# A change to a kernel

A Trainium2 kernel in raw Bass. Each change is traced through the code before it is run; then its result is given, and at the end why.

## The inputs

The reference program's inputs, by name, type and shape:

~~~text
x: float32 [8, 128, 128]
ctx_1024: float32 [8, 120, 128]
mask_BxSxS2_bf0: bool [8, 128, 120]
L0_attn_ln_g: float32 [128]
L0_attn_ln_b: float32 [128]
L0_attn_w_qkvb: float32 [128, 512]
L0_attn_b_qkvb: float32 [512]
L0_attn_w_out: float32 [128, 128]
L0_attn_b_out: float32 [128]
L0_xattn_Wq: float32 [128, 1024]
L0_xattn_Wk: float32 [128, 1024]
L0_xattn_Wv: float32 [128, 1024]
L0_xattn_Wr: float32 [128, 1024]
L0_xattn_ub_w: float32 [64]
L0_xattn_vb_w: float32 [64]
L0_xattn_head_w: float32 [128, 16]
L0_xattn_Wo: float32 [1024, 128]
L0_xattn_ln_g: float32 [128]
L0_xattn_ln_b: float32 [128]
L0_ffn_Wg: float32 [128, 8]
L0_ffn_W1: float32 [8, 128, 176]
L0_ffn_W2: float32 [8, 128, 176]
L0_ffn_W3: float32 [8, 176, 128]
L0_ffn_Ws1: float32 [128, 352]
L0_ffn_Ws2: float32 [128, 352]
L0_ffn_Ws3: float32 [352, 128]
~~~

## The kernel

This version passes the check below. Parts that the changes do not touch are left out, as marked.

~~~python
import concourse.bass as bass
from concourse import mybir
from contextlib import ExitStack
B, T, C = 8, 128, 128
NH, DH = 16, 8
CH = 32
NC = T // CH
J = 120
XH, DK = 16, 64
PAIRS = XH // 2
GB = 4
NG = B // GB
GT = GB * T
EXP, HID = 8, 176
REST = HID - 128
SHID = 352
HCH = EXP + EXP // 2 + 3
BANK = 512
LN_EPS = 1e-5
NORM_EPS = 1e-6
SCALE = float(C) ** -0.5
NEG = -2.0 ** 60
def layer(nc, x, ctxT, mask, w_qkvb, w_out, cols, rows, consts, Wq, Wk, Wv, WrT, Wo, head_w, rot_tab,
# ... lines 24 to 27 left out
    ALU = mybir.AluOpType
    ACT = mybir.ActivationFunctionType
    AX = mybir.AxisListType.X
    ctx = ExitStack()
    with ctx:
        def sb(name, shape, dt=fp32):
            return ctx.enter_context(nc.sbuf_tensor(name, shape, dt))
        def sem(name):
            return ctx.enter_context(nc.semaphore(name))
        hk = sb("hk", [128, PAIRS, B, J])
        hv = sb("hv", [J, B, XH * DK])
# ... lines 39 to 45 left out
        ident = sb("ident", [128, 128])
        same_head = sb("same_head", [128, 128])
# ... lines 48 to 54 left out
        small = sb("small", [128, 16])
        relb = sb("relb", [128, XH])
        st = sb("st", [128, B, 6])
        mv = sb("mv", [128, B, 2])
        rs = sb("rs", [128, B])
        var = sb("var", [128, B])
        neg_half = sb("neg_half", [128, B])
        nmax = sb("nmax", [128, XH * B])
        rsum = sb("rsum", [128, XH * B])
        gate = sb("gate", [128, B, XH])
        rden = sb("rden", [128, 2, GB])
        rt = sb("rt", [128, 12, GB, EXP])
        pw = sb("pw", [128, B, EXP])
        REGION = 26624
        region = sb("region", [128, REGION])
        at = [0]
        def cut(*shape, p=128):
            n = 1
            for s in shape:
                n *= s
            assert at[0] + n <= REGION, at[0] + n
            a = region[0:p, at[0]:at[0] + n]
            at[0] += n
            names = "abcd"[:len(shape)]
            if len(shape) == 1:
                return a
            return a.rearrange(f"p ({' '.join(names)}) -> p {' '.join(names)}",
                               **dict(zip(names, shape)))
        kx = cut(2, CH, B, DH + 1)
        mx = cut(2, CH, B, DH + 1)
        qx = cut(2, CH, B, DH)
        hist = cut(CH, B, DH + 1)
# ... lines 87 to 90 left out
        vT = cut(B * T)
        beta = cut(B * T)
        sel = cut(DH, 128)
        wqkvb_s = cut(4 * C)
        wout_s = cut(C)
        Wk_s = cut(XH * DK)
        Wv_s = cut(XH * DK)
        ctxT_s = cut(B, J)
        sq = z.rearrange("p b t -> p (b t)")
        attT = sq
        kk = xn.rearrange("p b t -> p (b t)")
        gT = kk
        at[0] = 0
        hqu = cut(4, GT)
        wsw = cut(2, GT)
        wrot = cut(4, GT)
# ... lines 107 to 115 left out
        fT = sb("fT", [128, B * T])
        terms = sb("terms", [128, 2, B, 2 * DH + 2])
        upd = sb("upd", [128, 2, B])
        ps = ctx.enter_context(nc.psum_tensor("ps", [128, 8, BANK], fp32))
        ld = {n: sem("ld_" + n) for n in
              ["x0", "x1", "cols", "rows", "ident", "same", "sel", "wqkvb", "wout", "ctx", "Wk", "Wv", "Wq",
               "Wr", "Wo", "tail", "mask", "moe"]}
# ... lines 123 to 126 left out
        zT_ps = sem("zT_ps")
        nT_ready = sem("nT_ready")
        k_ps = sem("k_ps")
        kT_ready = sem("kT_ready")
        sq_ready = sem("sq_ready")
        norm_ps = sem("norm_ps")
        norm_ready = sem("norm_ready")
        small_ready = sem("small_ready")
        beta_ps = sem("beta_ps")
        beta_ready = sem("beta_ready")
        v_ps = sem("v_ps")
        v_ready = sem("v_ready")
        q_ps = sem("q_ps")
# ... lines 140 to 143 left out
        values_ready = sem("values_ready")
        spread_ps = sem("spread_ps")
        spread_ev = sem("spread_ev")
        kx_ready = sem("kx_ready")
        scan_step = sem("scan_step")
        scan_done = sem("scan_done")
        att_ps = sem("att_ps")
        att_ev = sem("att_ev")
        ctxp_ps = sem("ctxp_ps")
        ctxp_ev = sem("ctxp_ev")
# ... lines 154 to 192 left out
        down_used = sem("down_used")
        stored = sem("stored")
        vec = sem("vec")
        pool_own = sem("pool_own")
        CTX_UNITS = [("k", g, p) for g in range(NG) for p in range(PAIRS)] + \
                    [("v", b, h) for b in range(B) for h in range(2)]
        CTX_SPLIT = 16
        NU = NG * XH
        NP = NU // 2
        TURNED, SCORES, SCALED, TURN, VALUES, LAST = 1, 2, 3, 4, 5, 6
        STEPS = NU + LAST
        HALF = XH - 1 + LAST
        POST_AT = {HALF + 1: (0, 1), HALF + 2: (2,), HALF + 3: (3, 4), HALF + 4: (5, 6), HALF + 5: (7, 8),
                   HALF + 6: (9,), HALF + 7: (10,)}
        Z3_AT = HALF + 8
        ROUTE_AT = Z3_AT + 1
        UP_FROM = max(NU, Z3_AT + 1)
        UP_EARLY = STEPS - UP_FROM
        S_BANK, W_BANK, HQ_BANK, PT_BANK, O_BANK, Y_BANK, MISC = 0, 2, 3, 4, 5, 6, 7
        def up_bank(u):
            return 2 if u < 3 or u % 2 == 0 else 0
        def expert(m, e):
            return 2 * e + m - 1
        block = ctx.enter_context(nc.Block())
        @block.sync
        def _(sp):
            for h in range(2):
                sp.dma_start(xs[:, h * GB:(h + 1) * GB, :],
                             x[h * GB:(h + 1) * GB, :, :].rearrange("b t c -> t b c")).then_inc(ld[f"x{h}"], 16)
            sp.dma_start(ident[:, :], consts[:, 0:128]).then_inc(ld["ident"], 16)
            sp.dma_start(wqkvb_s, w_qkvb).then_inc(ld["wqkvb"], 16)
            sp.dma_start(same_head[:, :], consts[:, 128:256]).then_inc(ld["same"], 16)
            sp.dma_start(sel.rearrange("p a b -> p (a b)"), consts[:, 256:256 + DH * 128]).then_inc(ld["sel"], 16)
            sp.dma_start(rows_s[:, :, :].rearrange("p a c -> p (a c)"),
                         rows.rearrange("a c -> (a c)").partition_broadcast(128)).then_inc(ld["rows"], 16)
            sp.dma_start(WrT_s[:, :, :], WrT).then_inc(ld["Wr"], 16)
            sp.dma_start(ctxT_s, ctxT).then_inc(ld["ctx"], 16)
            sp.dma_start(Wk_s, Wk).then_inc(ld["Wk"], 16)
            sp.dma_start(Wv_s, Wv).then_inc(ld["Wv"], 16)
            sp.dma_start(wout_s, w_out).then_inc(ld["wout"], 16)
            sp.dma_start(mask_s[:, :, :], mask).then_inc(ld["mask"], 16)
            sp.dma_start(Wq_s[:, :], Wq).then_inc(ld["Wq"], 16)
            sp.dma_start(turn_s[:, :], rot_tab).then_inc(ld["tail"], 16)
            sp.dma_start(hw_s[:, :], head_w).then_inc(ld["tail"], 16)
            sp.dma_start(Wg_s[:, :], Wg).then_inc(ld["tail"], 16)
            sp.dma_start(Wo_s[:, :, :], Wo).then_inc(ld["Wo"], 16)
            sp.wait_ge(x2_ps, NG)
            sp.dma_start(W1_s, W1).then_inc(ld["moe"], 16)
            sp.dma_start(W2_s, W2).then_inc(ld["moe"], 16)
            sp.dma_start(W3_s, W3).then_inc(ld["moe"], 16)
            for b in range(B):
                sp.wait_ge(down_used, 3 * (b + 1))
                sp.dma_start(out[b, :, :], y3[:, b, :]).then_inc(stored, 16)
            sp.wait_ge(stored, 16 * B)
        @block.gpsimd
        def _(pool):
            nc.gpsimd.memset(neg_half[:, :], -0.5).then_inc(pool_own, 1)
            pool.wait_ge(pool_own, 1)
            def inverse_roots(i, g):
                pool.wait_ge(var_ready, i + 1)
                nc.gpsimd.tensor_tensor(rs[:, g * GB:(g + 1) * GB], var[:, g * GB:(g + 1) * GB],
                                        neg_half[:, 0:GB], ALU.pow).then_inc(rs_ready, 1)
            for i in range(4):
                inverse_roots(i, i % 2)
            pool.wait_ge(xn_ready, B)
            nc.gpsimd.tensor_tensor(xs[:, :, :], xs[:, :, :], xn, ALU.add).then_inc(pool_own, 1)
            pool.wait_ge(pool_own, 2)
            pool.wait_ge(z_ready, B)
            pool.wait_ge(kT_ready, 2)
            kv = kT.rearrange("p (b t) -> p b t", b=B)
            kkv = kk.rearrange("p (b t) -> p b t", b=B)
            nc.gpsimd.memset(kkv[:, :, T - 1:T], 0.0).then_inc(kk_ready, 1)
            nc.gpsimd.tensor_tensor(kkv[:, :, 0:T - 1], kv[:, :, 0:T - 1], kv[:, :, 1:T],
                                    ALU.mult).then_inc(kk_ready, 1)
            pool.wait_ge(ld["rows"], 16)
            nc.gpsimd.tensor_tensor(xs[:, :, :], xs[:, :, :],
                                    rows_s[:, 0:1, :].to_broadcast([128, B, C]), ALU.add).then_inc(base_ready, 1)
            pool.wait_ge(ld["mask"], 16)
            nc.gpsimd.tensor_scalar(maskadd[:, :, :], mask_s[:, :, :], NEG, None, ALU.mult).then_inc(mask_ready, 1)
            for i in range(4, 6):
                inverse_roots(i, i % 2)
            for k in range(NU):
                pool.wait_ge(w_sines, k + 1)
                pool.wait_ge(w_cosines, k + 1)
                nc.gpsimd.tensor_tensor(wrot[:, k % 4, :], wrot[:, k % 4, :], wsw[:, k % 2, :],
                                        ALU.add).then_inc(w_ready, 1)
                for stage in POST_AT.get(k, ()):
                    if stage in (2, 9):
                        inverse_roots(6 + stage // 9, 0)
            for i in range(8, 10):
                inverse_roots(i, 1)
        @block.scalar
        def _(act):
            act.dma_start(cols_s[:, :], cols).then_inc(ld["cols"], 16)
            act.wait_ge(ld["cols"], 16)
            for h in range(2):
                act.wait_ge(zT_ps, h + 1)
                nc.scalar.activation(nT[:, h * GT:(h + 1) * GT], ps[:, h, :], ACT.Identity,
                                     scale=cols_s[:, 0:1], bias=cols_s[:, 1:2]).then_inc(nT_ready, 1)
            for h in range(2):
                act.wait_ge(k_ps, h + 1)
                nc.scalar.activation(sq[:, h * GT:(h + 1) * GT], ps[:, 2 + h, :], ACT.Square,
                                     bias=cols_s[:, 3:4]).then_inc(sq_ready, 1)
                nc.scalar.activation(kT[:, h * GT:(h + 1) * GT], ps[:, 2 + h, :], ACT.Identity,
                                     bias=cols_s[:, 3:4]).then_inc(kT_ready, 1)
            for h in range(2):
                act.wait_ge(norm_ps, h + 1)
                nc.scalar.activation(sq[:, h * GT:(h + 1) * GT], ps[:, 4 + h, :], ACT.Sqrt).then_inc(norm_ready, 1)
            def spread_out(dst, c, u):
                act.wait_ge(spread_ps, 4 * c + u + 1)
                for s in range(2):
                    j = 4 * (u % 2) + 2 * s
                    ins = nc.scalar.activation(
                        dst[:, c % 2, :, :, j:j + 2].rearrange("p t b j -> p j b t"),
                        ps[:, 2 * (u % 2) + s, :].rearrange("p (j b t) -> p j b t", j=2, b=B), ACT.Copy)
                return ins.then_inc(spread_ev, 1)
            def last_column(dst, src, c):
                return nc.scalar.activation(dst[:, c % 2, :, :, DH].rearrange("p t b -> p b t"),
                                            src.rearrange("p (b t) -> p b t", b=B)[:, :, c * CH:(c + 1) * CH],
                                            ACT.Copy)
            def chunk_out(c):
                if c >= 2:
                    act.wait_ge(scan_done, c - 1)
                spread_out(kx, c, 0)
                spread_out(kx, c, 1)
                last_column(kx, gT, c)
                last_column(mx, vT, c).then_inc(kx_ready, 1)
                if c >= 2:
                    act.wait_ge(att_ps, c - 1)
                spread_out(qx, c, 2)
                spread_out(qx, c, 3)
            def ctx_out(i):
                kind, a, h = CTX_UNITS[i]
                act.wait_ge(ctxp_ps, i + 1)
                if kind == "k":
                    nc.scalar.activation(hk[:, h, a * GB:(a + 1) * GB, :],
                                         ps[:, 4 + i % 3, 0:GB * J].rearrange("p (b j) -> p b j", b=GB),
                                         ACT.Copy).then_inc(ctxp_ev, 1)
                else:
                    nc.scalar.activation(hv[:, a, h * BANK:(h + 1) * BANK], ps[0:J, 4 + i % 3, :],
                                         ACT.Copy).then_inc(ctxp_ev, 1)
            def att_out(c):
                act.wait_ge(att_ps, c + 1)
                nc.scalar.activation(attT.rearrange("p (b t) -> p b t", b=B)[:, :, c * CH:(c + 1) * CH],
                                     ps[:, 7, (c % 2) * 256:(c % 2) * 256 + 256]
                                     .rearrange("p (b t) -> p b t", b=B), ACT.Copy).then_inc(att_ev, 1)
            spread_out(kx, 0, 0)
            act.wait_ge(small_ready, 1)
            for h in range(2):
                act.wait_ge(beta_ps, h + 1)
                nc.scalar.activation(beta[:, h * GT:(h + 1) * GT], ps[:, 6 + h, :], ACT.Tanh,
                                     bias=small[:, 0:1], scale=0.5).then_inc(beta_ready, 1)
            spread_out(kx, 0, 1)
            for h in range(2):
# ... lines 347 to 350 left out
            last_column(kx, gT, 0)
            act.wait_ge(values_ready, 1)
            last_column(mx, vT, 0).then_inc(kx_ready, 1)
            for h in range(2):
                act.wait_ge(q_ps, h + 1)
                nc.scalar.activation(qT[:, h * GT:(h + 1) * GT], ps[:, 6 + h, :], ACT.Identity,
                                     bias=cols_s[:, 2:3]).then_inc(q_ready, 1)
            spread_out(qx, 0, 2)
            spread_out(qx, 0, 3)
            act.wait_ge(relb_ps, 1)
            for r in range(2):
                nc.scalar.activation(relb[:, r:XH:2], ps[:, 6 + r, r:XH:2], ACT.Copy).then_inc(relb_ready, 1)
            chunk_out(1)
            for i in range(CTX_SPLIT):
                ctx_out(i)
            att_out(0)
            chunk_out(2)
            for i in range(CTX_SPLIT, len(CTX_UNITS)):
                ctx_out(i)
            att_out(1)
            chunk_out(3)
            att_out(2)
            att_out(3)
            def queries_out(g):
                act.wait_ge(qnT_ps, g + 1)
                nc.scalar.activation(qT[:, g * GT:(g + 1) * GT], ps[:, MISC if g else W_BANK, :],
                                     ACT.Copy).then_inc(qT_ready, 1)
            def hq_out(pair):
                act.wait_ge(hq_ps, pair + 1)
                if pair >= 4:
                    act.wait_ge(s_ps, 2 * (pair - 4) + 2)
                nc.scalar.activation(hqu[:, pair % 4, :], ps[:, HQ_BANK, :], ACT.Identity,
                                     scale=SCALE, bias=small[:, 1:2]).then_inc(hq_ev, 1)
# ... lines 384 to 401 left out
            def outputs_out(pair):
                act.wait_ge(o_ps, 2 * pair + 2)
                if pair >= 2:
                    act.wait_ge(y_ps, pair - 1)
                nc.scalar.activation(oT[:, pair % 2, :, :], ps[:, O_BANK, :].rearrange("p (b i) -> p b i", b=GB),
                                     ACT.Copy).then_inc(oT_ready, 1)
            def z3_out(g):
                act.wait_ge(z3T_ps, g + 1)
                nc.scalar.activation(qT[:, g * GT:(g + 1) * GT], ps[:, MISC, :], ACT.Copy).then_inc(z3T_ready, 1)
            def gate_act(g, i):
                u = g * HCH + i
                act.wait_ge(up_ps, u + 1)
                if u >= 4:
                    act.wait_ge(hid_ready, u - 3)
                nc.scalar.activation(gact[:, u % 4, :], ps[:, up_bank(u), :], ACT.Silu).then_inc(act_ready, 1)
            def route_exponentials(g):
                act.wait_ge(route_sub, g + 1)
                nc.scalar.activation(rt[:, 2, :, :], rt[:, 1, :, :], ACT.Exp).then_inc(route_exp, 1)
            nc.scalar.activation(ident_b[:, :], ident[:, :], ACT.Copy).then_inc(identb_ready, 1)
            queries_out(0)
            hq_out(0)
# ... lines 423 to 450 left out
        def _(dve):
            count = [0]
            norms = [0]
            def own(ins):
                ins.then_inc(vec, 1)
                count[0] += 1
            def settle():
                dve.wait_ge(vec, count[0])
            def stats(src, b0, b1):
                for b in range(b0, b1):
                    own(nc.vector.bn_stats(st[:, b, :], src[:, b, :]))
            def aggregate(b0, b1):
                settle()
                for b in range(b0, b1):
                    own(nc.vector.bn_aggr(mv[:, b, :], st[:, b, :]))
            def variance(b0, b1):
                settle()
                nc.vector.tensor_scalar(var[:, b0:b1], mv[:, b0:b1, 1], LN_EPS, None, ALU.add).then_inc(var_ready, 1)
                norms[0] += 1
            def normalise(dst, src, b0, b1, n, ready=None):
                dve.wait_ge(rs_ready, n)
                for b in range(b0, b1):
                    ins = nc.vector.tensor_scalar(dst[:, b, :], src[:, b, :], mv[:, b, 0:1], rs[:, b:b + 1],
                                                  ALU.subtract, ALU.mult)
                    if ready is None:
                        own(ins)
                    else:
                        ins.then_inc(ready, 1)
# ... lines 479 to 491 left out
            for h in range(2):
                normalise(xn, xs, h * GB, (h + 1) * GB, h + 1, xn_ready)
                dve.wait_ge(xn_ready, (h + 1) * GB)
                stats(xn, h * GB, (h + 1) * GB)
                aggregate(h * GB, (h + 1) * GB)
                variance(h * GB, (h + 1) * GB)
            nc.vector.tensor_scalar(small[:, 3:4], small[:, 2:3], SCALE, None, ALU.mult).then_inc(small_ready, 1)
            for h in range(2):
                normalise(z, xn, h * GB, (h + 1) * GB, h + 3, z_ready)
            dve.wait_ge(norm_ready, 2)
            own(nc.vector.tensor_scalar(sq, sq, NORM_EPS, None, ALU.max))
            settle()
            own(nc.vector.reciprocal(sq, sq))
            dve.wait_ge(beta_ready, 2)
            own(nc.vector.tensor_scalar(beta, beta, 0.5, 0.5, ALU.mult, ALU.add))
            settle()
            own(nc.vector.tensor_tensor(beta, beta, sq, ALU.mult))
            settle()
            own(nc.vector.scalar_tensor_tensor(fT[:, :], beta, -1.0, sq, ALU.mult, ALU.mult))
            settle()
            fv = fT[:, :].rearrange("p (b t) -> p b t", b=B)
            gv = gT.rearrange("p (b t) -> p b t", b=B)
            dve.wait_ge(kk_ps, 2)
            own(nc.vector.memset(gv[:, :, T - 1:T], 0.0))
            for h in range(2):
                nc.vector.tensor_tensor(gv[:, h * GB:(h + 1) * GB, 0:T - 1],
                                        ps[:, 4 + h, :].rearrange("p (b t) -> p b t", b=GB)[:, :, 0:T - 1],
                                        fv[:, h * GB:(h + 1) * GB, 1:T], ALU.mult).then_inc(share_ready, 1)
            dve.wait_ge(v_ready, 2)
            settle()
            nc.vector.tensor_tensor(vT, vT, beta, ALU.mult).then_inc(values_ready, 1)
            def reads(c):
                dve.wait_ge(kx_ready, c + 1)
                ft = fT[:, :].rearrange("p (b t) -> p t b", b=B)[:, c * CH:(c + 1) * CH, :]
                own(nc.vector.tensor_tensor(mx[:, c % 2, :, :, 0:DH], kx[:, c % 2, :, :, 0:DH],
                                            ft.unsqueeze(3).to_broadcast([128, CH, B, DH]), ALU.mult))
                settle()
            def read_state(t, prev):
                return nc.vector.tensor_tensor(terms[:, (t - 1) % 2, :, DH + 1:], hist[:, prev % CH, :, :],
                                               mx[:, (t // CH) % 2, t % CH, :, :], ALU.mult)
            def update(t):
                return nc.vector.tensor_reduce(upd[:, t % 2, :], terms[:, (t - 1) % 2, :, DH:], AX, ALU.add)
            reads(0)
            own(read_state(0, -1))
            settle()
            update(0).then_inc(scan_step, 1)
            for t in range(T):
                c, s = t // CH, t % CH
                done = 1 + 4 * t
                if s == CH - 1 and t < T - 1:
                    reads(c + 1)
                dve.wait_ge(scan_step, done)
                nc.vector.tensor_tensor(terms[:, t % 2, :, 0:DH + 1], kx[:, c % 2, s, :, :],
                                        upd[:, t % 2, :].unsqueeze(2).to_broadcast([128, B, DH + 1]),
                                        ALU.mult).then_inc(scan_step, 1)
                if t < T - 1:
                    read_state(t + 1, t - 1).then_inc(scan_step, 1)
                dve.wait_ge(scan_step, done + 1)
                nc.vector.tensor_tensor(hist[:, t % CH, :, 0:DH], hist[:, (t - 1) % CH, :, 0:DH],
                                        terms[:, t % 2, :, 0:DH], ALU.add).then_inc(scan_step, 1)
                if t < T - 1:
                    dve.wait_ge(scan_step, done + 2)
                    update(t + 1).then_inc(scan_step, 1)
                if s == CH - 1:
                    dve.wait_ge(scan_step, done + (3 if t < T - 1 else 2))
                    dve.wait_ge(spread_ev, 4 * c + 4)
                    nc.vector.tensor_tensor(qx[:, c % 2, :, :, :], hist[:, :, :, 0:DH], qx[:, c % 2, :, :, :],
                                            ALU.mult).then_inc(scan_done, 1)
            dve.wait_ge(base_ready, 1)
            for g in range(NG):
                b0, b1 = g * GB, (g + 1) * GB
                dve.wait_ge(x2_ps, g + 1)
                own(nc.vector.tensor_tensor(xs[:, b0:b1, :], xs[:, b0:b1, :],
                                            ps[:, g, :].rearrange("p (b c) -> p b c", b=GB), ALU.add))
# ... lines 566 to 571 left out
            def maximum(k):
                dve.wait_ge(s_ps, k + 1)
                nc.vector.tensor_reduce(nmax[:, GB * k:GB * k + GB],
                                        ps[:, S_BANK + k % 2, 0:GB * J].rearrange("p (b j) -> p b j", b=GB),
                                        AX, ALU.max, negate=True).then_inc(max_ready, 1)
            def denominators(k):
                dve.wait_ge(p_ready, k + 1)
                own(nc.vector.reciprocal(rden[:, k % 2, :], rsum[:, GB * k:GB * k + GB]))
            def gate_over_denominator(k):
                g, n = k // XH, k % XH
                settle()
                own(nc.vector.tensor_tensor(rden[:, k % 2, :], rden[:, k % 2, :],
                                            gate[:, g * GB:(g + 1) * GB, n], ALU.mult))
            def scale_rows(k):
                settle()
                nc.vector.tensor_tensor(pbuf[:, k % 4, :, :], pbuf[:, k % 4, :, :],
                                        rden[:, k % 2, :].unsqueeze(2).to_broadcast([128, GB, J]),
                                        ALU.mult).then_inc(p_scaled, 1)
            def table(i):
                return turn_s[:, i * T:(i + 1) * T].unsqueeze(1).to_broadcast([128, GB, T])
            def sines(k):
                n = k % XH
                dve.wait_ge(w_swapped, k + 1)
                if k >= 4:
                    dve.wait_ge(s_ps, k - 3)
                nc.vector.scalar_tensor_tensor(wrot[:, k % 4, :].rearrange("p (b i) -> p b i", b=GB),
                                               ps[:, W_BANK, :].rearrange("p (b i) -> p b i", b=GB),
                                               relb[:, n:n + 1], table(0), ALU.add, ALU.mult).then_inc(w_sines, 1)
            def cosines(k):
                v = wsw[:, k % 2, :].rearrange("p (b i) -> p b i", b=GB)
                nc.vector.tensor_tensor(v, v, table(1), ALU.mult).then_inc(w_cosines, 1)
            def turned_out(k):
                dve.wait_ge(pT_ps, k + 1)
                if k >= 4:
                    dve.wait_ge(o_ps, k - 3)
                nc.vector.tensor_copy(pT[:, k % 4, :, :], ps[0:J, PT_BANK, :].rearrange("p (b i) -> p b i", b=GB)
                                      ).then_inc(pT_ready, 1)
# ... lines 609 to 639 left out
            POST = 11
            def logits(g):
                dve.wait_ge(route_ps, g + 1)
                nc.vector.tensor_copy(rt[:, 0, :, :], ps[:, MISC, 0:GB * EXP].rearrange("p (b e) -> p b e", b=GB)
                                      ).then_inc(logits_ready, 1)
# ... lines 645 to 684 left out
            ROUTE = 13
            def hidden(g, i):
                u = g * HCH + i
                dve.wait_ge(act_ready, u + 1)
                if i == 0 and g:
                    dve.wait_ge(down_ps, g * GB * 3)
                nc.vector.tensor_tensor(hid[:, i, :], gact[:, u % 4, :], ps[:, up_bank(u) + 1, :],
                                        ALU.mult).then_inc(hid_ready, 1)
            def experts_sum(b):
                for m in range(3):
                    u = b * 3 + m
                    bank = 4 + u % 3
                    dve.wait_ge(down_ps, u + 1)
                    if m == 0:
                        nc.vector.tensor_tensor(y3[:, b, :], ps[:, bank, 0:C], xs[:, b, :],
                                                ALU.add).then_inc(down_used, 1)
                        continue
                    if m == 1:
                        dve.wait_ge(down_used, u)
                    for e in range(4):
                        ex = expert(m, e)
                        if e or m == 2:
                            settle()
                            dve.wait_ge(down_used, u)
                        ins = nc.vector.scalar_tensor_tensor(
                            y3[:, b, :], ps[:, bank, e * C:(e + 1) * C], pw[:, b, ex:ex + 1],
                            y3[:, b, :], ALU.mult, ALU.add)
                        if e == 3:
                            ins.then_inc(down_used, 1)
                        else:
                            own(ins)
            def attended(g):
                b0, b1 = g * GB, (g + 1) * GB
                dve.wait_ge(y_ps, (g + 1) * PAIRS)
                nc.vector.tensor_tensor(qn[:, b0:b1, :], qn[:, b0:b1, :],
                                        ps[:, Y_BANK, :].rearrange("p (b c) -> p b c", b=GB),
                                        ALU.add).then_inc(y_ready, 1)
            dve.wait_ge(ld["tail"], 48)
            dve.wait_ge(relb_ready, 2)
# ... lines 724 to 767 left out
                if i < ROUTE:
                    route(1, i)
            for b in range(GB, B):
                experts_sum(b)
        @block.tensor
        def _(pe):
            pe.wait_ge(ld["ident"], 16)
            for b in range(B):
                pe.wait_ge(z_ready, b + 1)
                ins = nc.tensor.transpose(ps[:, b // GB, (b % GB) * T:(b % GB + 1) * T], z[:, b, :], ident[:, :])
                if b % GB == GB - 1:
                    ins.then_inc(zT_ps, 1)
            pe.wait_ge(ld["wqkvb"], 16)
            def project(m, bank, done):
                for h in range(2):
                    pe.wait_ge(nT_ready, h + 1)
                    nc.tensor.matmul(ps[:, bank + h, :], wqkvb_s[:, m * C:(m + 1) * C], nT[:, h * GT:(h + 1) * GT],
                                     start=True, stop=True).then_inc(done, 1)
            def spread(c, u):
                src = kT if u < 2 else qT[:, :]
                for j in range(4):
                    ins = nc.tensor.matmul(
                        ps[:, 2 * (u % 2) + j // 2, (j % 2) * 256:(j % 2) * 256 + 256],
                        sel[:, 4 * (u % 2) + j, :],
                        src.rearrange("p (b t) -> p b t", b=B)[:, :, c * CH:(c + 1) * CH],
                        start=True, stop=True)
                ins.then_inc(spread_ps, 1)
            def spread_chunk(c):
                for u in range(4):
                    pe.wait_ge(spread_ev, 4 * c + u - 1)
                    spread(c, u)
            def head_sums(src, ready, bank, done):
                for h in range(2):
                    pe.wait_ge(ready, h + 1)
                    nc.tensor.matmul(ps[:, bank + h, :], same_head[:, :], src[:, h * GT:(h + 1) * GT],
                                     start=True, stop=True).then_inc(done, 1)
            project(1, 2, k_ps)
            pe.wait_ge(ld["same"], 16)
            head_sums(sq, sq_ready, 4, norm_ps)
            project(3, 6, beta_ps)
            pe.wait_ge(ld["sel"], 16)
            pe.wait_ge(kT_ready, 2)
            spread(0, 0)
            spread(0, 1)
            pe.wait_ge(norm_ready, 2)
            pe.wait_ge(kk_ready, 2)
            head_sums(kk, kk_ready, 4, kk_ps)
            pe.wait_ge(spread_ev, 1)
            project(2, 0, v_ps)
            pe.wait_ge(beta_ready, 2)
            project(0, 6, q_ps)
            pe.wait_ge(v_ready, 2)
            pe.wait_ge(q_ready, 2)
            spread(0, 2)
            pe.wait_ge(spread_ev, 2)
            spread(0, 3)
            def ctx_project(i):
                kind, a, h = CTX_UNITS[i]
                if i >= 3:
                    pe.wait_ge(ctxp_ev, i - 2)
                if kind == "k":
                    nc.tensor.matmul(ps[:, 4 + i % 3, 0:GB * J], Wk_s[:, h * 128:(h + 1) * 128],
                                     ctxT_s[:, a * GB:(a + 1) * GB, :],
                                     start=True, stop=True).then_inc(ctxp_ps, 1)
                else:
                    nc.tensor.matmul(ps[0:J, 4 + i % 3, :], ctxT_s[:, a, :], Wv_s[:, h * BANK:(h + 1) * BANK],
                                     start=True, stop=True).then_inc(ctxp_ps, 1)
            def attend(c):
                pe.wait_ge(scan_done, c + 1)
                if c >= 1:
                    pe.wait_ge(att_ev, c)
                for j in range(DH):
                    ins = nc.tensor.matmul(ps[:, 7, (c % 2) * 256:(c % 2) * 256 + 256], wout_s,
                                           qx[:, c % 2, :, :, j].rearrange("p t b -> p b t"),
                                           start=(j == 0), stop=(j == DH - 1))
                ins.then_inc(att_ps, 1)
            pe.wait_ge(ld["Wr"], 16)
            pe.wait_ge(small_ready, 1)
            for n in range(XH):
                r = 64 * (n % 2)
                ins = nc.tensor.matmul(ps[:, 6 + n % 2, n:n + 1], WrT_s[r:r + 64, n // 2, :], small[r:r + 64, 3:4],
                                       start=True, stop=True)
            ins.then_inc(relb_ps, 1)
            spread_chunk(1)
            pe.wait_ge(ld["ctx"], 16)
            pe.wait_ge(ld["Wk"], 16)
            pe.wait_ge(ld["Wv"], 16)
            pe.wait_ge(ld["wout"], 16)
            pe.wait_ge(relb_ready, 2)
            pe.wait_ge(share_ready, 2)
            for i in range(CTX_SPLIT):
                ctx_project(i)
            attend(0)
            spread_chunk(2)
            for i in range(CTX_SPLIT, len(CTX_UNITS)):
                ctx_project(i)
            attend(1)
            spread_chunk(3)
            attend(2)
            attend(3)
            pe.wait_ge(att_ev, 4)
            pe.wait_ge(spread_ev, 4 * NC)
            for b in range(B):
                ins = nc.tensor.transpose(ps[:, b // GB, (b % GB) * C:(b % GB + 1) * C],
                                          attT[:, b * T:(b + 1) * T], ident[:, :])
                if b % GB == GB - 1:
                    ins.then_inc(x2_ps, 1)
            def queries(g):
                for bl in range(GB):
                    pe.wait_ge(qn_ready, g * GB + bl + 1)
                    ins = nc.tensor.transpose(ps[:, MISC if g else W_BANK, bl * T:(bl + 1) * T],
                                              qn[:, g * GB + bl, :], ident[:, :])
                ins.then_inc(qnT_ps, 1)
            def hq_project(pair):
                g, p = pair // PAIRS, pair % PAIRS
                if pair:
                    pe.wait_ge(hq_ev, pair)
                nc.tensor.matmul(ps[:, HQ_BANK, :], Wq_s[:, p * 128:(p + 1) * 128],
                                 qT[:, g * GT:(g + 1) * GT], start=True, stop=True).then_inc(hq_ps, 1)
            def relative(k):
                n, r = k % XH, 64 * (k % 2)
                pe.wait_ge(hq_ev, k // 2 + 1)
                if k:
                    pe.wait_ge(w_swapped, k)
                    pe.wait_ge(w_sines, k)
                nc.tensor.matmul(ps[:, W_BANK, :], WrT_s[r:r + 64, n // 2, :], hqu[r:r + 64, (k // 2) % 4, :],
                                 start=True, stop=True).then_inc(w_ps, 1)
            def scores(k):
                g, n, r = k // XH, k % XH, 64 * (k % 2)
# ... lines 897 to 938 left out
            def gates():
                for b in range(B):
                    ins = nc.tensor.matmul(ps[:, MISC, b * XH:(b + 1) * XH], qT[:, b * T:(b + 1) * T], hw_s[:, :],
                                           start=True, stop=True)
                ins.then_inc(gate_ps, 1)
            def turn_z3(g):
                for bl in range(GB):
                    pe.wait_ge(z3_ready, g * GB + bl + 1)
                    ins = nc.tensor.transpose(ps[:, MISC, bl * T:(bl + 1) * T], qn[:, g * GB + bl, :], ident[:, :])
                ins.then_inc(z3T_ps, 1)
            def route(g):
                pe.wait_ge(z3T_ready, g + 1)
                for bl in range(GB):
                    b = g * GB + bl
                    ins = nc.tensor.matmul(ps[:, MISC, bl * EXP:(bl + 1) * EXP], qT[:, b * T:(b + 1) * T], Wg_s[:, :],
                                           start=True, stop=True)
                ins.then_inc(route_ps, 1)
# ... lines 956 to 1040 left out
    def heads(w):
        return np.ascontiguousarray(w.reshape(C, DK, XH).transpose(0, 2, 1).reshape(C, XH * DK))
    def by_pair(w):
        return np.ascontiguousarray(w.reshape(DK, PAIRS, 2, C).transpose(2, 0, 1, 3).reshape(128, PAIRS, C))
# ... lines 1045 to 1051 left out
    ident = (p[:, None] == p[None, :]).astype(np.float32)
# ... lines 1053 to 1090 left out
def kernel(**inputs):
# ... lines 1092 to 1098 left out
    for name, a in laid.items():
        a = np.ascontiguousarray(a)
        arrays[f"in_{name}"] = a
        args.append(nc.dram_tensor(f"in_{name}", a.shape, mb.dt.from_np(a.dtype), kind="ExternalInput").ap())
    args.append(nc.dram_tensor("out", (B, T, C), mb.dt.float32, kind="ExternalOutput").ap())
# ... lines 1104 to 1107 left out
~~~

## The check

Each version is built for the chip and then run in the instruction-level simulator with its race detector on. The run must end, and the outputs must be finite and agree with the reference within bounds. A version can fail by a data race, a semaphore race, a deadlock, NaN or inf, wrong values, a read of memory that it has not written, or a refusal by the build. The simulator fills memory that was never written with NaN and refuses most reads of bytes that still belong to an earlier tile. The race detector takes semaphore waits and drains, with what follows from them, as order. Queue order serves between TensorE's matmuls and transposes, except in the row-tile case below; on another engine it does not order a compute instruction's write after an earlier compute instruction's read, whatever the distance. It also counts as data races, when nothing orders them, two engines on one PSUM bank and 32-partition quadrant, reads included; two matmuls from different row tiles of one tiling mode into one bank and quadrant; and two Pool instructions in which different Q7 cores both read or both write the same 16 partitions, the cores being counted from each operand's start partition. A wait on an engine's compute instruction covers its earlier compute instructions. Most reads of SBUF or PSUM bytes last written under another tensor's name are refused, padding included.

## Change 1, to the kernel above

~~~diff
--- before.py
+++ after.py
@@ -58,7 +58,8 @@
         mv = sb("mv", [128, B, 2])
         rs = sb("rs", [128, B])
         var = sb("var", [128, B])
-        neg_half = sb("neg_half", [128, B])
+        neg_half = sb("neg_half", [128, B * NH])
+        inv = sb("inv", [128, B * NH])
         nmax = sb("nmax", [128, XH * B])
         rsum = sb("rsum", [128, XH * B])
         gate = sb("gate", [128, B, XH])
@@ -130,7 +131,10 @@
         kT_ready = sem("kT_ready")
         sq_ready = sem("sq_ready")
         norm_ps = sem("norm_ps")
-        norm_ready = sem("norm_ready")
+        norm_max = sem("norm_max")
+        inv_ready = sem("inv_ready")
+        inv_ps = sem("inv_ps")
+        inv_used = sem("inv_used")
         small_ready = sem("small_ready")
         beta_ps = sem("beta_ps")
         beta_ready = sem("beta_ready")
@@ -196,7 +200,10 @@
         pool_own = sem("pool_own")
         CTX_UNITS = [("k", g, p) for g in range(NG) for p in range(PAIRS)] + \
                     [("v", b, h) for b in range(B) for h in range(2)]
-        CTX_SPLIT = 16
+        CTX_PARTS = (6, 16, 23, len(CTX_UNITS))
+        SCAN_OPS = 5
+        CTX_LATE = T - 20
+        TAIL = 8
         NU = NG * XH
         NP = NU // 2
         TURNED, SCORES, SCALED, TURN, VALUES, LAST = 1, 2, 3, 4, 5, 6
@@ -219,6 +226,8 @@
             for h in range(2):
                 sp.dma_start(xs[:, h * GB:(h + 1) * GB, :],
                              x[h * GB:(h + 1) * GB, :, :].rearrange("b t c -> t b c")).then_inc(ld[f"x{h}"], 16)
+            sp.dma_start(ctxT_s, ctxT).then_inc(ld["ctx"], 16)
+            sp.dma_start(Wk_s, Wk).then_inc(ld["Wk"], 16)
             sp.dma_start(ident[:, :], consts[:, 0:128]).then_inc(ld["ident"], 16)
             sp.dma_start(wqkvb_s, w_qkvb).then_inc(ld["wqkvb"], 16)
             sp.dma_start(same_head[:, :], consts[:, 128:256]).then_inc(ld["same"], 16)
@@ -226,8 +235,6 @@
             sp.dma_start(rows_s[:, :, :].rearrange("p a c -> p (a c)"),
                          rows.rearrange("a c -> (a c)").partition_broadcast(128)).then_inc(ld["rows"], 16)
             sp.dma_start(WrT_s[:, :, :], WrT).then_inc(ld["Wr"], 16)
-            sp.dma_start(ctxT_s, ctxT).then_inc(ld["ctx"], 16)
-            sp.dma_start(Wk_s, Wk).then_inc(ld["Wk"], 16)
             sp.dma_start(Wv_s, Wv).then_inc(ld["Wv"], 16)
             sp.dma_start(wout_s, w_out).then_inc(ld["wout"], 16)
             sp.dma_start(mask_s[:, :, :], mask).then_inc(ld["mask"], 16)
@@ -256,6 +263,8 @@
                 inverse_roots(i, i % 2)
             pool.wait_ge(xn_ready, B)
             nc.gpsimd.tensor_tensor(xs[:, :, :], xs[:, :, :], xn, ALU.add).then_inc(pool_own, 1)
+            pool.wait_ge(norm_max, 1)
+            nc.gpsimd.tensor_tensor(inv[:, :], inv[:, :], neg_half[:, :], ALU.pow).then_inc(inv_ready, 1)
             pool.wait_ge(pool_own, 2)
             pool.wait_ge(z_ready, B)
             pool.wait_ge(kT_ready, 2)
@@ -284,6 +293,20 @@
         @block.scalar
         def _(act):
             act.dma_start(cols_s[:, :], cols).then_inc(ld["cols"], 16)
+            def ctx_out(i):
+                kind, a, h = CTX_UNITS[i]
+                act.wait_ge(ctxp_ps, i + 1)
+                if kind == "k":
+                    nc.scalar.activation(hk[:, h, a * GB:(a + 1) * GB, :],
+                                         ps[:, 4 + i % 3, 0:GB * J].rearrange("p (b j) -> p b j", b=GB),
+                                         ACT.Copy).then_inc(ctxp_ev, 1)
+                else:
+                    nc.scalar.activation(hv[:, a, h * BANK:(h + 1) * BANK], ps[0:J, 4 + i % 3, :],
+                                         ACT.Copy).then_inc(ctxp_ev, 1)
+            def ctx_part_out(part):
+                for i in range(CTX_PARTS[part - 1] if part else 0, CTX_PARTS[part]):
+                    ctx_out(i)
+            ctx_part_out(0)
             act.wait_ge(ld["cols"], 16)
             for h in range(2):
                 act.wait_ge(zT_ps, h + 1)
@@ -295,9 +318,6 @@
                                      bias=cols_s[:, 3:4]).then_inc(sq_ready, 1)
                 nc.scalar.activation(kT[:, h * GT:(h + 1) * GT], ps[:, 2 + h, :], ACT.Identity,
                                      bias=cols_s[:, 3:4]).then_inc(kT_ready, 1)
-            for h in range(2):
-                act.wait_ge(norm_ps, h + 1)
-                nc.scalar.activation(sq[:, h * GT:(h + 1) * GT], ps[:, 4 + h, :], ACT.Sqrt).then_inc(norm_ready, 1)
             def spread_out(dst, c, u):
                 act.wait_ge(spread_ps, 4 * c + u + 1)
                 for s in range(2):
@@ -321,16 +341,6 @@
                     act.wait_ge(att_ps, c - 1)
                 spread_out(qx, c, 2)
                 spread_out(qx, c, 3)
-            def ctx_out(i):
-                kind, a, h = CTX_UNITS[i]
-                act.wait_ge(ctxp_ps, i + 1)
-                if kind == "k":
-                    nc.scalar.activation(hk[:, h, a * GB:(a + 1) * GB, :],
-                                         ps[:, 4 + i % 3, 0:GB * J].rearrange("p (b j) -> p b j", b=GB),
-                                         ACT.Copy).then_inc(ctxp_ev, 1)
-                else:
-                    nc.scalar.activation(hv[:, a, h * BANK:(h + 1) * BANK], ps[0:J, 4 + i % 3, :],
-                                         ACT.Copy).then_inc(ctxp_ev, 1)
             def att_out(c):
                 act.wait_ge(att_ps, c + 1)
                 nc.scalar.activation(attT.rearrange("p (b t) -> p b t", b=B)[:, :, c * CH:(c + 1) * CH],
@@ -361,15 +371,14 @@
             for r in range(2):
                 nc.scalar.activation(relb[:, r:XH:2], ps[:, 6 + r, r:XH:2], ACT.Copy).then_inc(relb_ready, 1)
             chunk_out(1)
-            for i in range(CTX_SPLIT):
-                ctx_out(i)
+            ctx_part_out(1)
             att_out(0)
             chunk_out(2)
-            for i in range(CTX_SPLIT, len(CTX_UNITS)):
-                ctx_out(i)
+            ctx_part_out(2)
             att_out(1)
             chunk_out(3)
             att_out(2)
+            ctx_part_out(3)
             att_out(3)
             def queries_out(g):
                 act.wait_ge(qnT_ps, g + 1)
@@ -498,17 +507,15 @@
             nc.vector.tensor_scalar(small[:, 3:4], small[:, 2:3], SCALE, None, ALU.mult).then_inc(small_ready, 1)
             for h in range(2):
                 normalise(z, xn, h * GB, (h + 1) * GB, h + 3, z_ready)
-            dve.wait_ge(norm_ready, 2)
-            own(nc.vector.tensor_scalar(sq, sq, NORM_EPS, None, ALU.max))
+            dve.wait_ge(norm_ps, 1)
+            nc.vector.tensor_scalar(inv[:, :], ps[:, 4, 0:B * NH], NORM_EPS ** 2, None, ALU.max).then_inc(norm_max, 1)
+            dve.wait_ge(beta_ready, 2)
+            dve.wait_ge(inv_ps, 1)
+            r = ps[:, 6:8, :].rearrange("p a n -> p (a n)")
+            own(nc.vector.scalar_tensor_tensor(beta, beta, 1.0, r, ALU.add, ALU.mult))
             settle()
-            own(nc.vector.reciprocal(sq, sq))
-            dve.wait_ge(beta_ready, 2)
-            own(nc.vector.tensor_scalar(beta, beta, 0.5, 0.5, ALU.mult, ALU.add))
-            settle()
-            own(nc.vector.tensor_tensor(beta, beta, sq, ALU.mult))
-            settle()
-            own(nc.vector.scalar_tensor_tensor(fT[:, :], beta, -1.0, sq, ALU.mult, ALU.mult))
-            settle()
+            nc.vector.scalar_tensor_tensor(fT[:, :], beta, -0.5, r, ALU.mult, ALU.mult).then_inc(inv_used, 1)
+            dve.wait_ge(inv_used, 1)
             fv = fT[:, :].rearrange("p (b t) -> p b t", b=B)
             gv = gT.rearrange("p (b t) -> p b t", b=B)
             dve.wait_ge(kk_ps, 2)
@@ -519,44 +526,56 @@
                                         fv[:, h * GB:(h + 1) * GB, 1:T], ALU.mult).then_inc(share_ready, 1)
             dve.wait_ge(v_ready, 2)
             settle()
-            nc.vector.tensor_tensor(vT, vT, beta, ALU.mult).then_inc(values_ready, 1)
-            def reads(c):
+            nc.vector.scalar_tensor_tensor(vT, beta, 0.5, vT, ALU.mult, ALU.mult).then_inc(values_ready, 1)
+            def reads(t):
+                c, s = t // CH, t % CH
                 dve.wait_ge(kx_ready, c + 1)
-                ft = fT[:, :].rearrange("p (b t) -> p t b", b=B)[:, c * CH:(c + 1) * CH, :]
-                own(nc.vector.tensor_tensor(mx[:, c % 2, :, :, 0:DH], kx[:, c % 2, :, :, 0:DH],
-                                            ft.unsqueeze(3).to_broadcast([128, CH, B, DH]), ALU.mult))
-                settle()
+                ft = fT[:, :].rearrange("p (b t) -> p t b", b=B)[:, t, :]
+                return nc.vector.tensor_tensor(mx[:, c % 2, s, :, 0:DH], kx[:, c % 2, s, :, 0:DH],
+                                               ft.unsqueeze(2).to_broadcast([128, B, DH]), ALU.mult)
             def read_state(t, prev):
                 return nc.vector.tensor_tensor(terms[:, (t - 1) % 2, :, DH + 1:], hist[:, prev % CH, :, :],
                                                mx[:, (t // CH) % 2, t % CH, :, :], ALU.mult)
             def update(t):
                 return nc.vector.tensor_reduce(upd[:, t % 2, :], terms[:, (t - 1) % 2, :, DH:], AX, ALU.add)
-            reads(0)
+            def attend(c, s0, s1):
+                nc.vector.tensor_tensor(qx[:, c % 2, s0:s1, :, :], hist[:, s0:s1, :, 0:DH], qx[:, c % 2, s0:s1, :, :],
+                                        ALU.mult).then_inc(scan_done, 1)
+            own(reads(0))
+            own(reads(1))
+            settle()
             own(read_state(0, -1))
             settle()
             update(0).then_inc(scan_step, 1)
             for t in range(T):
                 c, s = t // CH, t % CH
-                done = 1 + 4 * t
-                if s == CH - 1 and t < T - 1:
-                    reads(c + 1)
+                done = SCAN_OPS * t + 1
+                if t + 2 < T:
+                    reads(t + 2).then_inc(scan_step, 1)
                 dve.wait_ge(scan_step, done)
+                n = done + (1 if t + 2 < T else 0)
                 nc.vector.tensor_tensor(terms[:, t % 2, :, 0:DH + 1], kx[:, c % 2, s, :, :],
                                         upd[:, t % 2, :].unsqueeze(2).to_broadcast([128, B, DH + 1]),
                                         ALU.mult).then_inc(scan_step, 1)
                 if t < T - 1:
                     read_state(t + 1, t - 1).then_inc(scan_step, 1)
-                dve.wait_ge(scan_step, done + 1)
+                dve.wait_ge(scan_step, n + 1)
                 nc.vector.tensor_tensor(hist[:, t % CH, :, 0:DH], hist[:, (t - 1) % CH, :, 0:DH],
                                         terms[:, t % 2, :, 0:DH], ALU.add).then_inc(scan_step, 1)
                 if t < T - 1:
-                    dve.wait_ge(scan_step, done + 2)
+                    dve.wait_ge(scan_step, n + 2)
                     update(t + 1).then_inc(scan_step, 1)
-                if s == CH - 1:
-                    dve.wait_ge(scan_step, done + (3 if t < T - 1 else 2))
+                if t == T - 1 - TAIL:
+                    dve.wait_ge(scan_step, n + 3)
                     dve.wait_ge(spread_ev, 4 * c + 4)
-                    nc.vector.tensor_tensor(qx[:, c % 2, :, :, :], hist[:, :, :, 0:DH], qx[:, c % 2, :, :, :],
-                                            ALU.mult).then_inc(scan_done, 1)
+                    attend(c, 0, CH - TAIL)
+                elif t == T - 1:
+                    dve.wait_ge(scan_step, n + 2)
+                    attend(c, CH - TAIL, CH)
+                elif s == CH - 1:
+                    dve.wait_ge(scan_step, n + 3)
+                    dve.wait_ge(spread_ev, 4 * c + 4)
+                    attend(c, 0, CH)
             dve.wait_ge(base_ready, 1)
             for g in range(NG):
                 b0, b1 = g * GB, (g + 1) * GB
@@ -771,6 +790,23 @@
                 experts_sum(b)
         @block.tensor
         def _(pe):
+            def ctx_project(i):
+                kind, a, h = CTX_UNITS[i]
+                if i >= 3:
+                    pe.wait_ge(ctxp_ev, i - 2)
+                if kind == "k":
+                    nc.tensor.matmul(ps[:, 4 + i % 3, 0:GB * J], Wk_s[:, h * 128:(h + 1) * 128],
+                                     ctxT_s[:, a * GB:(a + 1) * GB, :],
+                                     start=True, stop=True).then_inc(ctxp_ps, 1)
+                else:
+                    nc.tensor.matmul(ps[0:J, 4 + i % 3, :], ctxT_s[:, a, :], Wv_s[:, h * BANK:(h + 1) * BANK],
+                                     start=True, stop=True).then_inc(ctxp_ps, 1)
+            def ctx_part(part):
+                for i in range(CTX_PARTS[part - 1] if part else 0, CTX_PARTS[part]):
+                    ctx_project(i)
+            pe.wait_ge(ld["ctx"], 16)
+            pe.wait_ge(ld["Wk"], 16)
+            ctx_part(0)
             pe.wait_ge(ld["ident"], 16)
             for b in range(B):
                 pe.wait_ge(z_ready, b + 1)
@@ -803,43 +839,49 @@
                                      start=True, stop=True).then_inc(done, 1)
             project(1, 2, k_ps)
             pe.wait_ge(ld["same"], 16)
-            head_sums(sq, sq_ready, 4, norm_ps)
+            pe.wait_ge(ctxp_ev, CTX_PARTS[0])
+            pe.wait_ge(sq_ready, 2)
+            for b in range(B):
+                ins = nc.tensor.matmul(ps[:, 4, b * NH:(b + 1) * NH], sq[:, b * T:(b + 1) * T],
+                                       same_head[:, :].rearrange("p (h j) -> p h j", j=DH)[:, :, 0],
+                                       start=True, stop=True)
+            ins.then_inc(norm_ps, 1)
             project(3, 6, beta_ps)
             pe.wait_ge(ld["sel"], 16)
             pe.wait_ge(kT_ready, 2)
             spread(0, 0)
             spread(0, 1)
-            pe.wait_ge(norm_ready, 2)
+            pe.wait_ge(inv_ready, 1)
+            pe.wait_ge(beta_ready, 2)
+            for b in range(B):
+                ins = nc.tensor.matmul(ps[:, 6 + b // GB, (b % GB) * T:(b % GB + 1) * T],
+                                       inv[:, b * NH:(b + 1) * NH].unsqueeze(2).to_broadcast([128, NH, DH]),
+                                       ident[:, :], start=True, stop=True)
+            ins.then_inc(inv_ps, 1)
+            pe.wait_ge(norm_max, 1)
             pe.wait_ge(kk_ready, 2)
             head_sums(kk, kk_ready, 4, kk_ps)
             pe.wait_ge(spread_ev, 1)
             project(2, 0, v_ps)
-            pe.wait_ge(beta_ready, 2)
+            pe.wait_ge(inv_used, 1)
             project(0, 6, q_ps)
             pe.wait_ge(v_ready, 2)
             pe.wait_ge(q_ready, 2)
             spread(0, 2)
             pe.wait_ge(spread_ev, 2)
             spread(0, 3)
-            def ctx_project(i):
-                kind, a, h = CTX_UNITS[i]
-                if i >= 3:
-                    pe.wait_ge(ctxp_ev, i - 2)
-                if kind == "k":
-                    nc.tensor.matmul(ps[:, 4 + i % 3, 0:GB * J], Wk_s[:, h * 128:(h + 1) * 128],
-                                     ctxT_s[:, a * GB:(a + 1) * GB, :],
-                                     start=True, stop=True).then_inc(ctxp_ps, 1)
-                else:
-                    nc.tensor.matmul(ps[0:J, 4 + i % 3, :], ctxT_s[:, a, :], Wv_s[:, h * BANK:(h + 1) * BANK],
-                                     start=True, stop=True).then_inc(ctxp_ps, 1)
             def attend(c):
-                pe.wait_ge(scan_done, c + 1)
+                cuts = (0, CH) if c < NC - 1 else (0, CH - TAIL, CH)
                 if c >= 1:
                     pe.wait_ge(att_ev, c)
-                for j in range(DH):
-                    ins = nc.tensor.matmul(ps[:, 7, (c % 2) * 256:(c % 2) * 256 + 256], wout_s,
-                                           qx[:, c % 2, :, :, j].rearrange("p t b -> p b t"),
-                                           start=(j == 0), stop=(j == DH - 1))
+                o = ps[:, 7, (c % 2) * 256:(c % 2) * 256 + 256].rearrange("p (b t) -> p b t", b=B)
+                for part in range(len(cuts) - 1):
+                    pe.wait_ge(scan_done, c + 1 + part)
+                    t0, t1 = cuts[part], cuts[part + 1]
+                    for j in range(DH):
+                        ins = nc.tensor.matmul(o[:, :, t0:t1], wout_s,
+                                               qx[:, c % 2, t0:t1, :, j].rearrange("p t b -> p b t"),
+                                               start=(j == 0), stop=(j == DH - 1))
                 ins.then_inc(att_ps, 1)
             pe.wait_ge(ld["Wr"], 16)
             pe.wait_ge(small_ready, 1)
@@ -849,21 +891,19 @@
                                        start=True, stop=True)
             ins.then_inc(relb_ps, 1)
             spread_chunk(1)
-            pe.wait_ge(ld["ctx"], 16)
-            pe.wait_ge(ld["Wk"], 16)
             pe.wait_ge(ld["Wv"], 16)
             pe.wait_ge(ld["wout"], 16)
             pe.wait_ge(relb_ready, 2)
             pe.wait_ge(share_ready, 2)
-            for i in range(CTX_SPLIT):
-                ctx_project(i)
+            ctx_part(1)
             attend(0)
             spread_chunk(2)
-            for i in range(CTX_SPLIT, len(CTX_UNITS)):
-                ctx_project(i)
+            ctx_part(2)
             attend(1)
             spread_chunk(3)
             attend(2)
+            pe.wait_ge(scan_step, SCAN_OPS * CTX_LATE)
+            ctx_part(3)
             attend(3)
             pe.wait_ge(att_ev, 4)
             pe.wait_ge(spread_ev, 4 * NC)
~~~

### Trace

1. Hunks in order.
   - `neg_half` grows to [128, 128] and `inv` [128, 128] is new.
   - `norm_ready` goes. `norm_max`, `inv_ready`, `inv_ps` and `inv_used` come.
   - `CTX_PARTS = (6, 16, 23, 32)`, `SCAN_OPS = 5`, `CTX_LATE = 108`, `TAIL = 8`.
   - SP: the `ctxT_s` and `Wk_s` loads move earlier.
   - Pool: a `pow` over `inv`.
   - ACT: six context units go first, on banks 4 to 6, the `Sqrt` pass goes, and the remaining context units are in three parts.
   - DVE: `norm_max` from bank 4, then `beta` and `fT` from banks 6 and 7, and `vT` scaled by 0.5.
   - DVE scan: `reads` works per token, two tokens ahead, counted in `scan_step`. The last chunk's product is cut at 24.
   - PE: `ctx_part(0)` first, token-major norms in bank 4, inverse norms spread into banks 6 and 7, `attend` in cuts, and `ctx_part(3)` behind `scan_step` 540.

2. Early context units: can PE and ACT stall or collide? PE waits `ld["ctx"]` and `ld["Wk"]`, both from SP DMAs that wait on nothing. Units 0 to 5 use banks 4, 5, 6, 4, 5, 6. Unit 3 waits `ctxp_ev` 1, unit 4 waits 2 and unit 5 waits 3. ACT's `ctx_part_out(0)` needs `ctxp_ps` 1 to 6. The next users of banks 4 and 6 sit behind `pe.wait_ge(ctxp_ev, CTX_PARTS[0])`, which closes this place.

3. Norms. For each b, `sq[:, b*T:(b+1)*T]` is stationary [128, 128] and `same_head` taken with step 8 is moving [128, 16]. The output is [t, h] at columns 16b, 128 columns in bank 4. `pe.wait_ge(sq_ready, 2)` covers both halves of `sq`. DVE reads `ps[:, 4, 0:128]` after `norm_ps` 1 and writes all of `inv`. Pool waits `norm_max` 1 and raises it to -0.5. All 128 columns of `neg_half` come from the memset, waited by `pool_own` 1. Every `inv` byte has a writer before the `pow`.

4. Can Pool's new wait form a cycle? Before it, Pool has issued the four `inverse_roots` that DVE's normalisations need. DVE reaches `norm_max` through z, the transposes, `nT`, project and ACT's Square, none of which needs a later Pool instruction. No cycle there.

5. Inverse spread. The stationary operand is `inv[:, b*NH:(b+1)*NH]` broadcast over 8, so column h*8+d holds inv[t, h]. With `ident` moving, the result is r[c, t]. Banks 6 and 7 were beta's; `pe.wait_ge(beta_ready, 2)` stands before the overwrite. DVE waits `inv_ps`, and PE's q projection into the same banks waits `inv_used` 1. Each DVE instruction has one tensor from PSUM and one from SBUF, within the one-PSUM-input rule the Trainium skill states in its PSUM page. Bank 4 is rewritten by the kk sums after `norm_max` 1.

6. Values. With th = tanh, `beta` becomes (th+1)·r, `fT` is -0.5·(th+1)·r², and `vT` is 0.5·(th+1)·r·v. The old forms were -β·r² and β·r·v with β = 0.5·(th+1). They agree. The floor changes from norm at 1e-6 to squared norm at 1e-12, the same limit.

7. Scan counts, first trips. Before the loop, `reads(0)`, `reads(1)` and `read_state(0, -1)` count in `vec`; only `update(0)` gives `scan_step` 1. At t = 0, `done` = 1. The increments are `reads(2)` 2, terms 3, `read_state(1)` 4, hist 5, `update(1)` 6. Here n = 2: hist waits n+1 = 3 (terms) and update waits n+2 = 4 (read_state). At t = 1, `done` = 6, which equals the total. Good.

8. Middle trip, t = 62. `done` = 311 and the total is 1 + 5·62 = 311. `reads(64)` waits `kx_ready` 3, which ACT's `chunk_out(2)` gives after `scan_done` 1, and DVE gave that at t = 31. PE's `spread_chunk(2)` follows `attend(0)`, which also needs only `scan_done` 1. No stall. `reads(64)` rewrites `mx[:, 0, 0]`, whose reader `read_state(32)` was covered by earlier `scan_step` waits.

9. Do the operands of the step stay ordered? `read_state(t + 1)` reads mx written by `reads(t+1)` at trip t-1, older than `update(t)`, which `dve.wait_ge(scan_step, done)` covers. hist at t = 32 rewrites slot 0, read by the chunk product at t = 31. Its wait on terms of t = 32 covers that earlier product.

10. t = 119, the tail cut: `done` = 596, n = 597, and hist is n+3 = 600, which is what is waited. Slots 0 to 23 of chunk 3 (tokens 96 to 119) are complete. `scan_done` becomes 4. PE's first part waits c+1 = 4, and its second waits 5.

11. Last trips: does `done = SCAN_OPS * t + 1` still match when an instruction is skipped? `reads(t + 2)` is issued only under `if t + 2 < T`.
    - t = 125: 127 < 128, so five increments. The total after t = 0..125 is 1 + 126·5 = 631.
    - t = 126: `done` = 631, met. 128 < 128 is false, so no `reads`. The increments are terms 632, `read_state(127)` 633, hist 634, `update(127)` 635.
    - t = 127: `done` = 5·127 + 1 = 636. `dve.wait_ge(scan_step, done)` comes before terms, and nothing is issued ahead of it because `reads` is skipped again.

    The total is 635, so the wait is for 636. The adjustment `n = done + (1 if t + 2 < T else 0)` repairs only the counts inside a trip, and `done` is not lowered for the reads missed at 126.

12. Could another increment supply the missing one? Among the printed lines, `scan_step` is incremented only by DVE in this loop and at `update(0)`. PE only waits on it, at 540, reached at t = 108. Later DVE lines sit behind the blocked wait in its queue.

13. Consequence: DVE never issues terms for t = 127, so `scan_done` stays at 4. PE's `attend(3)` second part waits 5, ACT's `att_out(3)` waits `att_ps` 4, and `x2_ps` never arrives, so SP's expert loads and stores wait too. No engine can free another.

14. Remaining places. Parts 1 and 2 of the context units resume at unit 6 in bank 4 after `share_ready` 2 and `relb_ready` 2. ACT and PE agree on part 3, both between chunk 2's output and `attend(3)`'s. `attend`'s two parts use disjoint columns; the second `start` clears bits only after the first part's sums are complete, and clears no data. No race found ahead of the hang.

15. Weighing. The values and bank hand-overs close. The one fault is certain on every schedule: the last scan step waits for 636 increments when only 635 exist. The forecast is a hang in the vector queue at token 127.

Verdict before the run: it deadlocks (chance of passing: 2 in 100).

### Result

The version was refused by the build.

~~~text
AssertionError: matmul: the stationary operand (lhsT) lowers to [[128, 128], [1, 16], [0, 8]], which must be a [K, M] pattern with exactly one free dimension (got 3 dims including the partition dim); slice or rearrange lhsT so its free dims merge (the compiler back end: "RHS AP can only have one free dimension")
  line 1144, in kernel: layer(nc, *args)
  line 791, in layer: @block.tensor
  line 857, in _: ins = nc.tensor.matmul(ps[:, 6 + b // GB, (b % GB) * T:(b % GB + 1) * T],
~~~

## Trying a fix

The build refuses the inverse spread at line 857. The stationary operand `inv[:, b * NH:(b + 1) * NH].unsqueeze(2).to_broadcast([128, NH, DH])` lowers to `[[128, 128], [1, 16], [0, 8]]`: 16 heads at step 1, then 8 repeats at step 0. Two free dimensions with those steps cannot merge into the one that `lhsT` may have. The change's new matmul brought this in. The repeats can instead be stored in SBUF. `sq` has the needed 8·128 columns; its last readers are the norm matmuls, covered by `norm_ps`, and its next use is `attT`. DVE can fill it after the `pow`, without raising 1024 elements to a power. Behind this refusal stands step 11's count: token 127 waits for 636 when 635 exist, so `done` must drop by one there.

~~~diff
--- before.py
+++ after.py
@@ -510,4 +510,7 @@
             dve.wait_ge(norm_ps, 1)
             nc.vector.tensor_scalar(inv[:, :], ps[:, 4, 0:B * NH], NORM_EPS ** 2, None, ALU.max).then_inc(norm_max, 1)
+            dve.wait_ge(inv_ready, 1)
+            nc.vector.tensor_copy(sq.rearrange("p (n d) -> p n d", d=DH),
+                                  inv[:, :].unsqueeze(2).to_broadcast([128, B * NH, DH])).then_inc(inv_ready, 1)
             dve.wait_ge(beta_ready, 2)
             dve.wait_ge(inv_ps, 1)
@@ -550,5 +553,5 @@
             for t in range(T):
                 c, s = t // CH, t % CH
-                done = SCAN_OPS * t + 1
+                done = SCAN_OPS * t + 1 - max(0, t + 2 - T)
                 if t + 2 < T:
                     reads(t + 2).then_inc(scan_step, 1)
@@ -852,9 +855,9 @@
             spread(0, 0)
             spread(0, 1)
-            pe.wait_ge(inv_ready, 1)
+            pe.wait_ge(inv_ready, 2)
             pe.wait_ge(beta_ready, 2)
             for b in range(B):
                 ins = nc.tensor.matmul(ps[:, 6 + b // GB, (b % GB) * T:(b % GB + 1) * T],
-                                       inv[:, b * NH:(b + 1) * NH].unsqueeze(2).to_broadcast([128, NH, DH]),
+                                       sq[:, b * T:(b + 1) * T],
                                        ident[:, :], start=True, stop=True)
             ins.then_inc(inv_ps, 1)
~~~

The stationary operand becomes 128 contiguous columns, and column h·8+d still holds head h. PE waits for both `inv_ready` increments; DVE's comes after its wait on Pool's, so their order is fixed and no cycle appears. No memory is added. `done` becomes 635 at token 127 and is unchanged before it. The remaining risks are the broadcast copy's acceptance, the strided output of `attend`, and races that the early refusal hid. Chance of passing: 82 in 100.

The patched version passed the check.

The run confirms that the builder accepts the stored operand and the broadcast copy, and that the scan ends; it was not run on a chip. The patch cures both faults. It gives up the direct path from Pool's `pow` to PE: a copy of 1024 columns on DVE now stands between. The two edits were tested together, so neither is proven alone. The other printed stationary operands need no mending.

## Why change 1 failed

Outside the DoubleRow modes, a matmul's stationary operand must lower to a [K, M] pattern with exactly one free dimension. These two free dimensions could merge only if the outer step equalled the inner step times the inner count; here that would need 1 = 0 · 8. The rule comes from the message. Before the change, each printed stationary operand had one free step.

The second rule is that a running count computed from the trip number must be lowered for each counted instruction that a guard skips ahead of the wait, unless another increment supplies the missing one. Before the change, the only skips fell in the last trip, after its `done`.

On a chip. The build refuses this version, so no program exists and nothing reaches a chip.

The trace in hindsight. Step 5 went wrong. It took "The stationary operand is `inv[:, b*NH:(b+1)*NH]` broadcast over 8" straight to the values it yields. It checked DVE's PSUM inputs but not the form of PE's stationary operand. Others in the passing kernel, such as `wqkvb_s[:, m * C:(m + 1) * C]` and `sel[:, 4 * (u % 2) + j, :]`, were there to compare with.

The hang of steps 11 to 13 is a separate fault and recounts correctly. The build stopped first, so the hang was not run, and the patched version lowers the count for the last trip. Step 15 called it "The one fault", which was false. A build refusal also comes before any hang, which the ranking did not allow for.

Two details that did not decide the run were also wrong. Step 8 named `read_state(32)` as the reader of `mx[:, 0, 0]`, but token 32 uses `mx[:, 1, 0]`; the earlier reader of slot 0 in half 0 is `read_state(0, -1)`, which `settle()` covers. Step 12 placed `scan_step` 540 at t = 108, but it is the hist increment of t = 107, since trip 107 starts at 536 and hist is its fourth increment.

To carry over. When a change gives a matmul a broadcast or rearranged stationary operand, write out its [step, count] pairs and check that the free dimensions merge into one, before tracing values or waits.
